# Transformer block: linear attention, MLP, top-8 mixture of experts, windowed attention

A Trainium2 kernel in raw Bass, and a series of changes to it. Each change is traced through the code, then its result is given.

The kernel loops over four rows of 1024 tokens, and each row passes through linear attention with an MLP, a mixture of experts, windowed attention and a second mixture of experts, in two groups of 512 tokens. The sync engine loads the weights and each row into `x_in` and stores `x_out`; the tensor engine fills eight PSUM banks by transposes and matmuls; the scalar engine copies banks out and applies the table functions; the vector engine does normalisation, routing and residual adds into `xs`; the `pool` engine builds constants and multiplies. Every engine runs its own stream, and semaphores alone order them. Their counts grow over all rows, so a threshold given by `after` is `row` times the increments per row plus a count within the row, plus one because the sync engine raises each such semaphore once at the start. Buffers with two slots are reused when a wait shows that the use two tiles earlier has ended.

## The inputs

The reference program's inputs, by name, type and shape:

~~~text
L0_attn_a_x: float32 [4, 1024, 128]
L0_attn_a_Wq: float32 [128, 128]
L0_attn_a_Wk: float32 [128, 128]
L0_attn_a_Wv: float32 [128, 128]
L0_attn_a_lambda_params: float32 [4]
L0_attn_a_g1: float32 [128]
L0_attn_a_g2: float32 [8]
L0_attn_a_g3: float32 [128]
L0_attn_a_W1: float32 [128, 128]
L0_attn_a_W2: float32 [128, 128]
L0_attn_b_w_qkv: float32 [384, 128]
L0_attn_b_w_out: float32 [128, 128]
L0_attn_b_b_out: float32 [128]
L0_ffn_gate_w: float32 [32, 128]
L0_ffn_gate_up_w: float32 [32, 128, 128]
L0_ffn_down_w: float32 [32, 128, 64]
~~~

## The kernel

This version passes the check below. Parts that the changes do not touch are left out, as marked.

~~~python
from contextlib import ExitStack
import numpy as np
import concourse.bass as bass
from concourse import mybir
F32 = mybir.dt.float32
F32R = mybir.dt.float32r
BF16 = mybir.dt.bfloat16
I32 = mybir.dt.int32
ALU = mybir.AluOpType
ACT = mybir.ActivationFunctionType
AX_X = mybir.AxisListType.X
P = 128
ROWS, SEQ, D = 4, 1024, 128
T = 4
GT = T * P
G = SEQ // GT
TILES = SEQ // P
STAGES = 4 * G
H, HD = 16, 8
HALF = HD // 2
NE, ED = 32, 64
TOP = 8
CH = NE * ED // P
MOE = 2 * G
QB = 32
WIN = 64
KW = WIN + QB
HG = P // QB
NB = P // QB
NEG = -3.0e38
LN_EPS = 1e-5
RMS_EPS = float(np.finfo(np.float32).eps)
LAMBDA_INIT = 0.8 - 0.6 * float(np.exp(-0.3 * 0))
KV_SCALE = 1.0 / float(np.sqrt(D // 2))
Q_SCALE = 1.0 / float(np.sqrt(HD))
RSQRT_MAGIC = float(0x5F3759DF)
VECTOR_STEPS = 300
SCALAR_STEPS = 8
def hybrid_block(nc, x, wqkv_a, lam, g1, g2, g3, w1, w2, wqkv_b, wout, bout, wgate, wg, wu, wd, out):
    x_rows = x.rearrange("(r t p) d -> r p t d", r=ROWS, p=P)
    out_rows = out.rearrange("(r t p) d -> r p t d", r=ROWS, p=P)
    with ExitStack() as ctx:
        def sb(name, shape, dt=F32):
            return ctx.enter_context(nc.sbuf_tensor(name, shape, dt))
        def sem(name):
            return ctx.enter_context(nc.semaphore(name))
# ... lines 47 to 101 left out
        bank = [ctx.enter_context(nc.psum_tensor(f"bank{i}", [P, 512], F32)) for i in range(6)]
        sc4 = ctx.enter_context(nc.psum_tensor("bank67", [P, 2, 512], F32))
# ... lines 104 to 120 left out
        y_copied, y_turned = sem("y_copied"), sem("y_turned")
        q_ready, k_ready, q_masked, k_copied = sem("q_ready"), sem("k_ready"), sem("q_masked"), sem("k_copied")
        v_ready, v_copied, scores_ready, max_ready = (
            sem("v_ready"), sem("v_copied"), sem("scores_ready"), sem("max_ready"))
        probs_ready, inv_ready, probs_normed = sem("probs_ready"), sem("inv_ready"), sem("probs_normed")
        probsT_ready, probsT_by_act, probsT_by_dve = (
            sem("probsT_ready"), sem("probsT_by_act"), sem("probsT_by_dve"))
        mix_ready, mix_picked, proj_ready = sem("mix_ready"), sem("mix_picked"), sem("proj_ready")
        loads = [(qkv_a_w[:], wqkv_a), (w1_w[:], w1), (w2_w[:], w2), (qkv_b_w[:], wqkv_b), (out_w[:], wout),
                 (bout_row[:], bout.rearrange("(a n) -> a n", a=1)), (router_w[:], wgate),
                 (down_w[:], wd.rearrange("(c p) d -> p c d", p=P)),
                 (g1_col[:], g1.rearrange("(p a) -> p a", a=1)), (g2_row[:], g2.partition_broadcast(P)),
                 (g3_row[:], g3.partition_broadcast(P)), (lam_row[:], lam.partition_broadcast(P))]
        N_LOADS = len(loads)
        def after(row, per_row, n):
            return row * per_row + max(n, 0) + 1
        block = ctx.enter_context(nc.Block())
        @block.sync
        def _(sp):
            for started in (attnT_copied, attnT_ready, attn_added, attn_ready, combT_copied, combT_ready, comb_ready, down_done,
                      elu_ready, eneg_ready, expd_ready, gate_ready, gated_ready, gelu_ready, hid_gated, hid_ready,
                      inv_ready, k_copied, k_ready, kv_summed, kv_terms_ready, logits_ready, max_ready, mix_picked,
                      mix_ready, mlp_ready, probsT_by_act, probsT_by_dve, probsT_ready, probs_normed, probs_ready,
                      proj_ready, q_masked, q_ready, qkv_ready, residual_done, scores_ready, shifted_ready, silu_ready,
                      spread_ready, up_ready, v_copied, v_ready, x_loaded, x_stored, y_copied, y_turned, zT_copied,
                      zT_ready, z_ready, zlo_ready):
                sp.sem_inc(started, 1)
            for dst, src in loads:
                sp.dma_start(dst, src).then_inc(weights_in, 16)
            sp.dma_start(stage_w[:], wg).then_inc(weights_in, 16)
            sp.wait_ge(const_ready, 2)
            sp.dma_start(stage_w[:], wu).then_inc(weights_in, 16)
            with sp.Fori(0, ROWS) as row:
                sp.wait_ge(attn_added, after(row, G, 0))
                sp.dma_start(x_in[:], x_rows[row]).then_inc(x_loaded, 16)
                sp.wait_ge(residual_done, after(row, STAGES, STAGES))
                sp.dma_start(out_rows[row], x_out[:]).then_inc(x_stored, 16)
            sp.wait_ge(x_stored, ROWS * 16 + 1)
        @block.gpsimd
        def _(pool):
            n = [0]
            def step(ins):
                n[0] += 1
                ins.then_inc(pool_const, 1)
                pool.wait_ge(pool_const, n[0])
            step(pool.memset(ident[:], 0.0))
            step(pool.memset(ident_bf[:], 0.0))
            for t in (ident, ident_bf):
                step(pool.affine_select(out=t[:], in_=t[:], compare_op=ALU.not_equal, fill=1.0, base=0,
                                        pattern=[[-1, P]], channel_multiplier=1))
            step(pool.memset(ones_row[:], 1.0))
            step(pool.memset(head_bits[:], 1.0))
            step(pool.affine_select(out=head_bits[:], in_=head_bits[:], compare_op=ALU.is_ge, fill=0.0, base=0,
                                    pattern=[[-HG * HD, HG], [-HD, HG]], channel_multiplier=1))
            step(pool.affine_select(out=head_bits[:], in_=head_bits[:], compare_op=ALU.is_ge, fill=0.0,
                                    base=HD - 1, pattern=[[HG * HD, HG], [HD, HG]], channel_multiplier=-1))
            step(pool.memset(window[:], 0.0))
            for j in range(HG):
                rows = window[QB * j:QB * (j + 1)]
                step(pool.affine_select(out=rows, in_=rows, compare_op=ALU.is_gt, fill=NEG, base=0,
                                        pattern=[[0, 2], [0, NB], [1, KW]], channel_multiplier=-1))
                step(pool.affine_select(out=rows, in_=rows, compare_op=ALU.is_ge, fill=NEG, base=WIN,
                                        pattern=[[0, 2], [0, NB], [-1, KW]], channel_multiplier=1))
            for b in range(WIN // QB):
                step(pool.memset(window[:, 0, b, 0:WIN - QB * b], NEG))
            step(pool.memset(expert_sel[:], 0.0))
            for part in range(3):
                step(pool.affine_select(out=expert_sel[:], in_=expert_sel[:], compare_op=ALU.not_equal,
                                        fill=1.0, base=-NE * part, pattern=[[-1, NE], [0, ED]],
                                        channel_multiplier=1))
            step(pool.memset(seqT[:, 0:WIN], 0.0))
            step(pool.memset(keysT[:, 0:WIN], 0.0))
            pool.memset(kv_coef[:], KV_SCALE).then_inc(const_ready, 1)
            with pool.Fori(0, ROWS) as row:
                for g in range(G):
                    for t in range(T):
                        i = T * g + t
                        pool.wait_ge(elu_ready, after(row, TILES, i + 1))
                        pool.wait_ge(kv_summed, after(row, TILES, i - 1))
                        k = elu[:, t % 2, D:2 * D].rearrange("p (h e) -> p e h", e=HD)
                        v = qkv[:, t % 2, 2 * D:3 * D].rearrange("p (h d) -> p d h", d=HD)
                        pool.tensor_tensor(
                            kv_terms[:, t % 2].rearrange("p (e d h) -> p e d h", e=HD, d=HD),
                            k.unsqueeze(2).broadcast_to([P, HD, HD, H]),
                            v.unsqueeze(1).broadcast_to([P, HD, HD, H]), ALU.mult).then_inc(kv_terms_ready, 1)
                    pool.wait_ge(attn_ready, after(row, G, g + 1))
                    pool.wait_ge(x_loaded, after(row, 16, 16))
                    if g == 0:
                        pool.wait_ge(residual_done, after(row, STAGES, 0))
                    pool.tensor_tensor(xs[:, T * g:T * g + T], x_in[:, T * g:T * g + T], attn_sum[:],
                                       ALU.add).then_inc(attn_added, 1)
                for i in range(TILES):
                    pool.wait_ge(inv_ready, after(row, TILES, i + 1))
                    pr = probs[:, i % 2]
                    pool.tensor_tensor(pr, pr, prob_inv[:, i % 2].unsqueeze(2).broadcast_to([P, NB * HG, KW]),
                                       ALU.mult).then_inc(probs_normed, 1)
        @block.scalar
        def _(act):
            act.wait_ge(weights_in, 16 * (N_LOADS + 1))
            act.wait_ge(setup_step, 1)
            act.activation(lam_exp[:], lam_prod[:], ACT.Exp).then_inc(setup_step, 1)
            with act.Fori(0, ROWS) as row:
                n_step = [0]
                def step(ins):
                    n_step[0] += 1
                    ins.then_inc(scalar_step, 1)
                    act.wait_ge(scalar_step, row * SCALAR_STEPS + n_step[0])
                for g in range(G):
                    act.wait_ge(zT_ready, after(row, STAGES, g + 1))
                    act.wait_ge(qkv_ready, after(row, TILES, T * g))
                    act.activation(zT[:], bank[7], ACT.Copy).then_inc(zT_copied, 1)
                    for t in range(T):
                        i = T * g + t
                        act.wait_ge(qkv_ready, after(row, TILES, i + 1))
                        act.wait_ge(kv_terms_ready, after(row, TILES, i - 1))
                        act.activation(qkv[:, t % 2], bank[t % 2][:, 0:3 * D], ACT.Copy)
                        step(act.activation(eneg[:, t % 2], bank[t % 2][:, 0:2 * D], ACT.Relu, scale=-1.0))
                        act.activation(eneg[:, t % 2], eneg[:, t % 2], ACT.Exp, scale=-1.0).then_inc(eneg_ready, 1)
                    act.wait_ge(attnT_ready, after(row, G, g + 1))
                    act.activation(attnT[:], bank[6], ACT.Copy).then_inc(attnT_copied, 1)
                    act.wait_ge(hid_ready, after(row, G, g + 1))
                    act.activation(hidT[:], bank[5][:], ACT.Gelu).then_inc(gelu_ready, 1)
                def experts(f, k):
                    act.wait_ge(zT_ready, after(row, STAGES, k + 1))
                    act.wait_ge(up_ready, after(row, MOE * CH, f * CH))
                    act.activation(z_hi[:], bank[7], ACT.Copy).then_inc(zT_copied, 1)
                    act.wait_ge(shifted_ready, after(row, MOE, f + 1))
                    act.activation(expd[:], shifted[:], ACT.Exp).then_inc(expd_ready, 1)
                    for c in range(CH):
                        if c == 2:
                            act.wait_ge(combT_ready, after(row, MOE, f + 1))
                            act.activation(combT[:], bank[7][0:3 * NE, 0:GT // 2].bitcast(BF16),
                                           ACT.Copy).then_inc(combT_copied, 1)
                        n = f * CH + c
                        act.wait_ge(gate_ready, after(row, MOE * CH, n + 1))
                        act.wait_ge(gated_ready, after(row, MOE * CH, n - 1))
                        act.activation(silu[:, c % 2], bank[c % 2][:], ACT.Silu).then_inc(silu_ready, 1)
                    act.wait_ge(down_done, after(row, MOE * CH, f * CH + CH))
                    act.activation(yT[:], bank[6], ACT.Copy).then_inc(y_copied, 1)
                for g in range(G):
                    experts(g, G + g)
                for g in range(G):
                    act.wait_ge(zT_ready, after(row, STAGES, 2 * G + g + 1))
                    act.activation(seqT[:, WIN + GT * g:WIN + GT * (g + 1)], bank[7], ACT.Copy).then_inc(zT_copied, 1)
                    act.wait_ge(q_ready, after(row, G, g + 1))
                    act.wait_ge(scores_ready, after(row, TILES, T * g))
                    for j in range(HG):
                        a = act.activation(qm[:, :, j, :], bank[6].rearrange("p (b q) -> p b q", q=QB),
                                           ACT.Copy, scale=q_mask[:, j:j + 1])
                    a.then_inc(q_masked, 1)
                    act.wait_ge(k_ready, after(row, G, g + 1))
                    act.activation(keysT[:, WIN + GT * g:WIN + GT * (g + 1)], bank[7], ACT.Copy).then_inc(k_copied, 1)
                    def transposed(i):
                        for b in range(0, NB, 2):
                            act.wait_ge(probsT_ready, after(row, TILES * NB, i * NB + b + 1))
                            act.wait_ge(mix_ready, after(row, TILES, i))
                            act.activation(probsT[:, b], bank[4 + b % 2][0:KW, :], ACT.Copy).then_inc(probsT_by_act, 1)
                    for t in range(T):
                        i = T * g + t
                        act.wait_ge(v_ready, after(row, TILES, i + 1))
                        act.wait_ge(mix_ready, after(row, TILES, i - 1))
                        act.activation(vals[:, i % 2], bank[7][0:KW, :], ACT.Copy).then_inc(v_copied, 1)
                        act.wait_ge(max_ready, after(row, TILES, i + 1))
                        act.wait_ge(probsT_ready, after(row, TILES * NB, (i - 1) * NB))
                        for hg in range(HG):
                            for b in range(NB):
                                m = hg * NB + b
                                a = act.activation(probs[:, i % 2, m], bank[hg][:, b * KW:(b + 1) * KW], ACT.Exp,
                                                   bias=neg_max[:, i % 2, m:m + 1],
                                                   accum_out=prob_sum[:, i % 2, m:m + 1])
                        a.then_inc(probs_ready, 1)
                        if t:
                            transposed(i - 1)
# ... lines 294 to 298 left out
        def _(dve):
# ... lines 300 to 305 left out
            dve.wait_ge(setup_step, 2)
            dve.tensor_tensor(gate_lo[:], stage_w[:], gate_hi[:], ALU.subtract).then_inc(const_ready, 1)
            dve.tensor_tensor(router_lo[:], router_w[:], router_hi[:], ALU.subtract)
            dve.wait_ge(weights_in, 16 * (N_LOADS + 2))
# ... lines 310 to 315 left out
            dve.wait_ge(setup_step, 6)
            dve.wait_ge(const_ready, 2)
            dve.tensor_scalar(kv_coef[:, HALF * HD:], kv_coef[:, HALF * HD:], lam_diff[:, 0:1], None, ALU.mult)
            dve.tensor_scalar(g2_row[:], g2_row[:], 1.0 - LAMBDA_INIT, None, ALU.mult)
            dve.tensor_reduce(head_mask[:], head_bits[:].rearrange("p g j -> p j g"), AX_X, ALU.add).then_inc(setup_step, 1)
            dve.wait_ge(setup_step, 7)
            dve.tensor_scalar(q_mask[:], head_mask[:], Q_SCALE, None, ALU.mult).then_inc(const_ready, 1)
            dve.wait_ge(const_ready, 3)
            with dve.Fori(0, ROWS) as row:
                n_step = [0]
                def mark(ins):
                    n_step[0] += 1
                    ins.then_inc(vector_step, 1)
                def settle():
                    dve.wait_ge(vector_step, row * VECTOR_STEPS + n_step[0])
                def step(ins):
                    mark(ins)
                    settle()
                def carry():
                    dve.memset(wait_carrier[:], 0.0)
                def inv_sqrt(y, v, tmp):
                    step(dve.tensor_single_scalar(tmp.bitcast(I32), v.bitcast(I32), 1, ALU.arith_shift_right))
                    step(dve.tensor_scalar(y.bitcast(I32), tmp.bitcast(I32), -1.0, RSQRT_MAGIC, ALU.mult, ALU.add))
                    for _ in range(3):
                        step(dve.tensor_tensor(tmp, y, y, ALU.mult))
                        step(dve.scalar_tensor_tensor(out=tmp, in0=tmp, scalar=-0.5, in1=v, op0=ALU.mult,
                                                      op1=ALU.mult))
                        step(dve.scalar_tensor_tensor(out=y, in0=tmp, scalar=1.5, in1=y, op0=ALU.add,
                                                      op1=ALU.mult))
                def norm(src, g, k, with_rms):
                    for t in range(T):
                        ins = dve.bn_stats(stats[:, t], src[:, T * g + t])
                    step(ins)
                    carry()
                    for t in range(T):
                        ins = dve.bn_aggr(moments[:, t], stats[:, t])
                    step(ins)
                    step(dve.tensor_scalar(var_eps[:], moments[:, :, 1], LN_EPS, None, ALU.add))
                    inv_sqrt(rstd[:], var_eps[:], newton[:, 0:T])
                    if with_rms:
                        step(dve.tensor_tensor(msq[:], rstd[:], rstd[:], ALU.mult))
                        step(dve.tensor_tensor(msq[:], msq[:], moments[:, :, 1], ALU.mult))
                        step(dve.tensor_scalar(msq[:], msq[:], RMS_EPS, None, ALU.add))
                        inv_sqrt(rms[:], msq[:], newton[:, 0:T])
                        step(dve.tensor_tensor(rstd[:], rstd[:], rms[:], ALU.mult))
                    dve.wait_ge(zT_ready, after(row, STAGES, k))
                    for t in range(T):
                        ins = dve.tensor_scalar(z[:, t], src[:, T * g + t], moments[:, t, 0:1], rstd[:, t:t + 1],
                                                ALU.subtract, ALU.mult)
                    ins.then_inc(z_ready, 1)
                def elus(i):
                    dve.wait_ge(eneg_ready, after(row, TILES, i + 1))
                    dve.wait_ge(kv_terms_ready, after(row, TILES, i - 1))
                    dve.scalar_tensor_tensor(out=elu[:, i % 2], in0=eneg[:, i % 2], scalar=-1.0,
                                             in1=qkv[:, i % 2, 0:2 * D], op0=ALU.add, op1=ALU.max)\
                       .then_inc(elu_ready, 1)
                def attend(i):
                    dve.wait_ge(kv_terms_ready, after(row, TILES, i + 1))
                    dve.tensor_reduce(kv[:], kv_terms[:, i % 2].rearrange("p (c h) -> p c h", h=H), AX_X,
                                      ALU.add).then_inc(kv_summed, 1)
                    dve.wait_ge(kv_summed, after(row, TILES, i + 1))
                    step(dve.tensor_tensor(kv[:], kv[:], kv_coef[:], ALU.mult))
                    q = elu[:, i % 2, 0:D].rearrange("p (h e) -> p h e", e=HD)
                    kvT = kv[:].rearrange("p (e d) -> p d e", d=HD)
                    step(dve.tensor_tensor(w_terms[:].rearrange("p (h d e) -> p h d e", h=H, d=HD),
                                           q.unsqueeze(2).broadcast_to([P, H, HD, HD]),
                                           kvT.unsqueeze(1).broadcast_to([P, H, HD, HD]), ALU.mult))
                    mark(dve.tensor_reduce(attn[:, i % T], w_terms[:].rearrange("p (c e) -> p c e", e=HD), AX_X,
                                           ALU.add))
                for g in range(G):
                    dve.wait_ge(x_loaded, after(row, 16, 16))
                    norm(x_in, g, g, True)
                    elus(T * g)
                    for t in range(T):
                        if t + 1 < T:
                            elus(T * g + t + 1)
                        attend(T * g + t)
                    settle()
                    flat = "p t (h d) -> p (t h) d"
                    a3 = attn[:].rearrange(flat, d=HD)
                    step(dve.tensor_tensor(squares[:], attn[:], attn[:], ALU.mult))
                    step(dve.tensor_reduce(head_ms[:], squares[:].rearrange(flat, d=HD), AX_X, ALU.add))
                    step(dve.tensor_scalar(head_ms[:], head_ms[:], 1.0 / HD, RMS_EPS, ALU.mult, ALU.add))
                    inv_sqrt(head_rms[:], head_ms[:], newton[:])
                    step(dve.tensor_tensor(a3, a3, head_rms[:].unsqueeze(2).broadcast_to([P, T * H, HD]), ALU.mult))
                    step(dve.tensor_tensor(a3, a3, g2_row[:].unsqueeze(1).broadcast_to([P, T * H, HD]), ALU.mult))
# ... lines 402 to 407 left out
                    step(ins)
                    dve.wait_ge(attnT_ready, after(row, G, g))
                    dve.wait_ge(attn_added, after(row, G, g))
                    dve.tensor_tensor(attn_sum[:], attn[:], gain[:], ALU.mult).then_inc(attn_ready, 1)
                    dve.wait_ge(mlp_ready, after(row, G, g + 1))
                    dve.wait_ge(attn_added, after(row, G, g + 1))
                    xg = xs[:, T * g:T * g + T].rearrange("p t d -> p (t d)")
                    dve.tensor_tensor(xg, xg, bank[4][:], ALU.add).then_inc(residual_done, 1)
                def experts(f, g, k, dst):
                    dve.wait_ge(residual_done, after(row, STAGES, k - G + 1))
                    norm(xs, g, k, False)
                    dve.wait_ge(zT_copied, after(row, STAGES, k + 1))
                    dve.wait_ge(up_ready, after(row, MOE * CH, f * CH))
                    dve.tensor_tensor(z_lo[:], bank[7], z_hi[:], ALU.subtract).then_inc(zlo_ready, 1)
                    dve.wait_ge(logits_ready, after(row, MOE, f + 1))
                    step(dve.tensor_copy(logits[:].rearrange("p t e -> p (t e)"), bank[7][:, 0:T * NE]))
                    carry()
                    for t in range(T):
                        ins = dve.max(top[:, t], logits[:, t])
                    step(ins)
                    dve.tensor_tensor(shifted[:], logits[:], top[:, :, 0:1].broadcast_to([P, T, NE]),
                                      ALU.subtract).then_inc(shifted_ready, 1)
                    dve.wait_ge(expd_ready, after(row, MOE, f + 1))
                    carry()
                    for t in range(T):
                        ins = dve.max(top_exp[:, t], expd[:, t])
                    step(ins)
                    carry()
                    for t in range(T):
                        ins = dve.match_replace(replaced[:, t], top_exp[:, t], expd[:, t], -1.0)
                    mark(ins)
                    step(dve.tensor_reduce(top_sum[:], top_exp[:], AX_X, ALU.add))
                    mark(dve.reciprocal(top_inv[:], top_sum[:]))
                    step(dve.scalar_tensor_tensor(out=comb[:], in0=replaced[:], scalar=0.0, in1=expd[:],
                                                  op0=ALU.is_lt, op1=ALU.mult))
                    step(dve.tensor_tensor(comb[:], comb[:], top_inv[:].unsqueeze(2).broadcast_to([P, T, NE]),
                                           ALU.mult))
                    dve.wait_ge(combT_ready, after(row, MOE, f))
                    step(dve.tensor_copy(comb_parts[:, :, 0], comb[:]))
                    step(dve.tensor_tensor(comb_rest[:, 0], comb[:], comb_parts[:, :, 0], ALU.subtract))
                    step(dve.tensor_copy(comb_parts[:, :, 1], comb_rest[:, 0]))
                    step(dve.tensor_tensor(comb_rest[:, 1], comb_rest[:, 0], comb_parts[:, :, 1], ALU.subtract))
                    dve.tensor_copy(comb_parts[:, :, 2], comb_rest[:, 1]).then_inc(comb_ready, 1)
                    def gate(c):
                        n = f * CH + c
                        dve.wait_ge(silu_ready, after(row, MOE * CH, n + 1))
                        dve.wait_ge(up_ready, after(row, MOE * CH, n + 1))
                        dve.wait_ge(hid_gated, after(row, MOE * CH, n - 1))
                        dve.tensor_tensor(gated[:, c % 2], silu[:, c % 2], bank[2 + c % 2][:], ALU.mult)\
                           .then_inc(gated_ready, 1)
                    gate(0)
                    for c in range(CH):
                        n = f * CH + c
                        if c + 1 < CH:
                            gate(c + 1)
                        dve.wait_ge(gated_ready, after(row, MOE * CH, n + 1))
                        dve.wait_ge(spread_ready, after(row, MOE * CH, n + 1))
                        dve.wait_ge(down_done, after(row, MOE * CH, n - 1))
                        dve.tensor_tensor(hid[:, c % 2], gated[:, c % 2], bank[4 + c % 2][:], ALU.mult)\
                           .then_inc(hid_gated, 1)
                    dve.wait_ge(y_turned, after(row, MOE, f + 1))
                    if dst is x_out:
                        dve.wait_ge(x_stored, after(row, 16, 0))
                    flat = "p t d -> p (t d)"
                    dve.tensor_tensor(dst[:, T * g:T * g + T].rearrange(flat), xs[:, T * g:T * g + T].rearrange(flat),
                                      bank[7], ALU.add).then_inc(residual_done, 1)
                for g in range(G):
                    experts(g, g, G + g, xs)
                for g in range(G):
                    dve.wait_ge(residual_done, after(row, STAGES, G + g + 1))
                    norm(xs, g, 2 * G + g, False)
                    def finish(i):
                        for b in range(1, NB, 2):
                            dve.wait_ge(probsT_ready, after(row, TILES * NB, i * NB + b + 1))
                            dve.wait_ge(mix_ready, after(row, TILES, i))
                            dve.tensor_copy(probsT[:, b], bank[4 + b % 2][0:KW, :]).then_inc(probsT_by_dve, 1)
                        dve.wait_ge(mix_ready, after(row, TILES, i + 1))
                        if i % T == 0:
                            dve.wait_ge(proj_ready, after(row, G, i // T))
                        mix = bank[6].rearrange("p (b j q) -> p j b q", b=NB, j=HG)
                        part = lambda a: a.rearrange("p (b q) -> p b q", q=QB)
                        step(dve.tensor_scalar(part(mix_part[:, 0]), mix[:, 0], head_mask[:, 0:1], None, ALU.mult))
                        for j in range(1, HG):
# ... lines 491 to 495 left out
                            else:
                                ins.then_inc(mix_picked, 1)
                    for t in range(T):
                        i = T * g + t
                        dve.wait_ge(scores_ready, after(row, TILES, i + 1))
                        dve.wait_ge(probs_ready, after(row, TILES, i - 1))
                        for hg in range(HG):
                            ins = dve.tensor_reduce(neg_max[:, i % 2, hg * NB:(hg + 1) * NB],
                                                    bank[hg][:, 0:NB * KW].rearrange("p (b k) -> p b k", k=KW),
                                                    AX_X, ALU.max, negate=True)
                        ins.then_inc(max_ready, 1)
                        if t:
                            finish(i - 1)
                        dve.wait_ge(probs_ready, after(row, TILES, i + 1))
                        dve.reciprocal(prob_inv[:, i % 2], prob_sum[:, i % 2]).then_inc(inv_ready, 1)
                    finish(T * g + T - 1)
                    dve.wait_ge(proj_ready, after(row, G, g + 1))
                    xg = xs[:, T * g:T * g + T].rearrange("p t d -> p (t d)")
                    dve.tensor_tensor(xg, xg, bank[7], ALU.add).then_inc(residual_done, 1)
                for g in range(G):
                    experts(G + g, g, 3 * G + g, x_out)
                assert n_step[0] == VECTOR_STEPS, n_step[0]
        @block.tensor
        def _(pe):
            pe.wait_ge(const_ready, 3)
            pe.wait_ge(setup_step, 7)
            with pe.Fori(0, ROWS) as row:
                def turn(k):
                    pe.wait_ge(z_ready, after(row, STAGES, k + 1))
                    pe.wait_ge(residual_done, after(row, STAGES, k if k % G == 0 or k >= G else 0))
                    for t in range(T):
                        mm = pe.transpose(bank[7][:, P * t:P * (t + 1)], z[:, t], ident[:])
                    mm.then_inc(zT_ready, 1)
                for g in range(G):
                    if g:
                        pe.wait_ge(zT_copied, after(row, STAGES, g))
                    turn(g)
                    pe.wait_ge(zT_copied, after(row, STAGES, g + 1))
                    for t in range(T):
                        i = T * g + t
                        pe.wait_ge(eneg_ready, after(row, TILES, i - 1))
                        pe.matmul(bank[t % 2][:, 0:3 * D], zT[:, P * t:P * (t + 1)], qkv_a_w[:],
                                  start=True, stop=True).then_inc(qkv_ready, 1)
                    pe.wait_ge(attn_ready, after(row, G, g + 1))
                    for t in range(T):
                        mm = pe.transpose(bank[6][:, P * t:P * (t + 1)], attn_sum[:, t], ident[:])
                    mm.then_inc(attnT_ready, 1)
                    pe.wait_ge(attnT_copied, after(row, G, g + 1))
                    pe.matmul(bank[5][:], w1_w[:], attnT[:], start=True, stop=True).then_inc(hid_ready, 1)
                    pe.wait_ge(gelu_ready, after(row, G, g + 1))
                    pe.wait_ge(residual_done, after(row, STAGES, g))
                    for t in range(T):
                        mm = pe.matmul(bank[4][:, P * t:P * (t + 1)], hidT[:, P * t:P * (t + 1)], w2_w[:],
                                       start=True, stop=True)
                    mm.then_inc(mlp_ready, 1)
                def experts(f, k):
                    turn(k)
                    pe.wait_ge(zT_copied, after(row, STAGES, k + 1))
                    pe.wait_ge(zlo_ready, after(row, MOE, f + 1))
                    for t in range(T):
                        cols = slice(P * t, P * (t + 1))
                        for a, b, first, last in ((z_hi, router_hi, True, False), (z_hi, router_lo, False, False),
                                                  (z_lo, router_hi, False, True)):
                            mm = pe.matmul(bank[7][:, NE * t:NE * (t + 1)], a[:, cols], b[:], start=first, stop=last)
                    mm.then_inc(logits_ready, 1)
                    for s in range(CH + 2):
                        if s < CH:
# ... lines 563 to 571 left out
                        if s == 1:
                            pe.wait_ge(comb_ready, after(row, MOE, f + 1))
                            for t in range(T):
                                mm = pe.transpose(bank[7][0:3 * NE, P // 2 * t:P // 2 * (t + 1)].bitcast(BF16),
                                                  comb_parts[:, t].rearrange("p a e -> p (a e)"), ident_bf[:])
                            mm.then_inc(combT_ready, 1)
                        if 1 <= s <= CH:
                            n = f * CH + s - 1
# ... lines 580 to 665 left out
_NAMES = ("x", "wqkv_a", "lam", "g1", "g2", "g3", "w1", "w2", "wqkv_b", "wout", "bout", "wgate", "wg", "wu", "wd")
def kernel(L0_attn_a_x, L0_attn_a_Wq, L0_attn_a_Wk, L0_attn_a_Wv, L0_attn_a_lambda_params, L0_attn_a_g1,
# ... lines 668 to 684 left out
    for name, a in zip(_NAMES, arrays):
        a = np.ascontiguousarray(a)
        feeds[name] = a
        args.append(nc.dram_tensor(name, a.shape, mybir.dt.from_np(a.dtype), kind="ExternalInput").ap())
    args.append(nc.dram_tensor("out", (ROWS * SEQ, D), F32, kind="ExternalOutput").ap())
# ... lines 690 to 693 left out
~~~

## The check

Each version is built for the chip and then run in the instruction-level simulator with its race detector on. The run must end, and the outputs must be finite and agree with the reference within bounds. A version can fail by a data race (a PSUM bank conflict among them), a semaphore race, a deadlock, NaN or inf, wrong values, a read of memory that it has not written, or a refusal by the build. The simulator fills memory that was never written with NaN and refuses most reads of bytes that still belong to an earlier tile.

## Change 1, to the kernel above

~~~diff
--- before.py
+++ after.py
@@ -332,7 +332,7 @@
                     mark(ins)
                     settle()
                 def carry():
-                    dve.memset(wait_carrier[:], 0.0)
+                    dve.wait_ge(const_ready, 3)
                 def inv_sqrt(y, v, tmp):
                     step(dve.tensor_single_scalar(tmp.bitcast(I32), v.bitcast(I32), 1, ALU.arith_shift_right))
                     step(dve.tensor_scalar(y.bitcast(I32), tmp.bitcast(I32), -1.0, RSQRT_MAGIC, ALU.mult, ALU.add))
~~~

The change makes `carry()` issue `dve.wait_ge(const_ready, 3)` where it issued a memset of `wait_carrier`. Two things are to be checked: whether every `bn_aggr`, `max` and `match_replace` after `carry()` starts only once the preceding `settle()` or `expd_ready` wait has been met, and whether `const_ready` stands at three or more wherever `carry()` is called.

`step` attaches `then_inc(vector_step, 1)` to an instruction and then waits for `row * VECTOR_STEPS + n_step[0]`. In `norm` that wait covers the last of four `bn_stats`, and the other three stand ahead of it in the vector engine's strict FIFO queue. In `experts` it covers the copy into `logits`, and later the last `max` into `top_exp`; `expd_ready` has its own `dve.wait_ge`. Each of these waits still stands in the stream before `carry()`, so a further wait adds a condition and takes none away. The Trainium skill's page "VectorE: DVE Perf Modes" states that a semaphore by itself removes the stale same-engine read, so no memset is needed between. The memset had no `then_inc`, so the 300 counted steps per row stay as they were.

`const_ready` gets one from the `kv_coef` memset, one from `gate_lo` and one from `q_mask`. The vector engine passes `dve.wait_ge(const_ready, 3)` just before `with dve.Fori(0, ROWS) as row:`, and `carry()` is defined and called inside that loop. Increments only raise the count, so each new wait is met at once.

Verdict: it passes the check.

Result: the version passed the check.

## Change 2, to the kernel above

~~~diff
--- before.py
+++ after.py
@@ -421,14 +421,12 @@
                     dve.tensor_tensor(z_lo[:], bank[7], z_hi[:], ALU.subtract).then_inc(zlo_ready, 1)
                     dve.wait_ge(logits_ready, after(row, MOE, f + 1))
                     step(dve.tensor_copy(logits[:].rearrange("p t e -> p (t e)"), bank[7][:, 0:T * NE]))
-                    carry()
                     for t in range(T):
                         ins = dve.max(top[:, t], logits[:, t])
                     step(ins)
                     dve.tensor_tensor(shifted[:], logits[:], top[:, :, 0:1].broadcast_to([P, T, NE]),
                                       ALU.subtract).then_inc(shifted_ready, 1)
                     dve.wait_ge(expd_ready, after(row, MOE, f + 1))
-                    carry()
                     for t in range(T):
                         ins = dve.max(top_exp[:, t], expd[:, t])
                     step(ins)
~~~

The change removes the two `carry()` calls that stand before the `dve.max` loops in the vector engine's `experts`. Two things are to be checked: whether every `dve.max` into `top` still reads `logits` only after the `tensor_copy` that writes it has completed, and whether every `dve.max` into `top_exp` still reads `expd` only after `expd_ready` has reached its threshold.

The copy of `bank[7][:, 0:T * NE]` into `logits` is wrapped in `step`, which attaches `then_inc(vector_step, 1)` and waits in the same stream for that count. The four `dve.max(top[:, t], logits[:, t])` follow that wait in the strict FIFO queue, so the first of them starts after the copy has completed and the other three come later still. The Trainium skill's page "VectorE: DVE Perf Modes" says that a semaphore removes the stale same-engine read, without an instruction in between. The removed memset wrote only `wait_carrier` and raised no semaphore, so `n_step` still reaches 300.

`expd` is written by the scalar engine's `act.activation(expd[:], shifted[:], ACT.Exp).then_inc(expd_ready, 1)`, once per call of `experts`, four times a row. The vector engine's threshold is `after(row, MOE, f + 1)`, which is `row * 4 + f + 2` on a semaphore raised once at the start: exactly the increments up to this call. That wait now stands directly before the four `max` into `top_exp`, so none of them reads `expd` early. The later `match_replace` loop keeps its own `step` wait.

Verdict: it passes the check.

Result: the version passed the check.

## Change 3, to the kernel above

~~~diff
--- before.py
+++ after.py
@@ -133,7 +133,7 @@
                  (g3_row[:], g3.partition_broadcast(P)), (lam_row[:], lam.partition_broadcast(P))]
         N_LOADS = len(loads)
         def after(row, per_row, n):
-            return row * per_row + max(n, 0) + 1
+            return row * per_row + max(n, 0)
         block = ctx.enter_context(nc.Block())
         @block.sync
         def _(sp):
@@ -204,9 +204,9 @@
                             k.unsqueeze(2).broadcast_to([P, HD, HD, H]),
                             v.unsqueeze(1).broadcast_to([P, HD, HD, H]), ALU.mult).then_inc(kv_terms_ready, 1)
                     pool.wait_ge(attn_ready, after(row, G, g + 1))
-                    pool.wait_ge(x_loaded, after(row, 16, 16))
+                    pool.wait_ge(x_loaded, row * 16 + 16)
                     if g == 0:
-                        pool.wait_ge(residual_done, after(row, STAGES, 0))
+                        pool.wait_ge(residual_done, row * STAGES)
                     pool.tensor_tensor(xs[:, T * g:T * g + T], x_in[:, T * g:T * g + T], attn_sum[:],
                                        ALU.add).then_inc(attn_added, 1)
                 for i in range(TILES):
~~~

The change drops the `+ 1` from `after` and writes two `pool` thresholds as plain products, keeping the opening `sp.sem_inc(started, 1)` loop. Two things are to be checked: whether each wait through `after` passes only when the producer increment it stands for has occurred, and whether the `pool` waits on `x_loaded` and `residual_done` still order its accesses to `x_in` and `xs`.

`sp.sem_inc(started, 1)` still raises `zT_ready` to one, and `after(row, STAGES, g + 1)` in row 0, group 0 is now 1. After its setup `Exp` the scalar engine meets that wait with no transpose made, and the `qkv_ready` wait asks for 0. `act.activation(zT[:], bank[7], ACT.Copy)` then reads half of the tensor named `"bank67"`. Its data should come from the tensor engine's `turn(0)`, held behind `pe.wait_ge(setup_step, 7)` and `pe.wait_ge(const_ready, 3)`. The vector engine's setup reaches those counts only past `dve.wait_ge(setup_step, 2)`, which needs the scalar `Exp`, and past the `wu` load. The copy therefore reads PSUM that was never written.

The `pool` waits fall short too. `row * 16 + 16` on a semaphore starting at one is met by 15 of 16 increments, and `row * STAGES`, after row 0, by one stage too few. They come later: the load of `x_in` follows `sp.wait_ge(const_ready, 2)`, which needs `gate_lo`, itself behind that `Exp`. The `elu_ready` wait of the `pool` loop is also met early, so after its 25 awaited constant steps `pool` would read an unwritten `elu`, a failure of the same kind.

Verdict: it reads memory that it has not written, or goes out of bounds.

Result: the version read memory that it had not written, or went out of bounds.

~~~text
RuntimeError: Attempt to read data for psum tensor bank67 (id: 7) accessed memory that's uninitialized
~~~

## Change 4, to the kernel above

~~~diff
--- before.py
+++ after.py
@@ -383,7 +383,7 @@
                     mark(dve.tensor_reduce(attn[:, i % T], w_terms[:].rearrange("p (c e) -> p c e", e=HD), AX_X,
                                            ALU.add))
                 for g in range(G):
-                    dve.wait_ge(x_loaded, after(row, 16, 16))
+                    dve.wait_ge(x_loaded, row * 16 + 16)
                     norm(x_in, g, g, True)
                     elus(T * g)
                     for t in range(T):
~~~

The change sets the vector engine's `x_loaded` threshold before `norm(x_in, g, g, True)` to `row * 16 + 16` in place of `after(row, 16, 16)`. Two things are to be checked: whether that threshold, with `x_loaded` starting at one, is reached only when the row's whole load is in `x_in`, and whether in later rows it cannot be met by earlier rows' increments.

`x_loaded` is in the `started` list, so it stands at 1 before the first row's load. That load, `sp.dma_start(x_in[:], x_rows[row]).then_inc(x_loaded, 16)`, takes it from 1 to 17. In row 0 the vector engine now waits for `row * 16 + 16`, which is 16, and 16 is reached when 15 of the 16 increments have arrived. The Trainium skill's page "DMA: Bandwidth & Descriptors" says that up to 16 DMA engines finish independently, each posting its own increment after its own data, and that only the full 16 means that everything has landed. With 128 partitions the load uses all 16 engines, so one engine's share of `x_in` can be missing when `norm(x_in, g, g, True)` starts its `bn_stats`.

In row r the semaphore stands at `16 * r + 1` before the load, and the threshold is `16 * r + 16`. Earlier rows alone never meet it, but the same 15 increments of the current load do. The `pool` wait keeps the full count, yet it does not order the vector engine's `bn_stats` of the row's first group. The vector engine's wait can pass part-way through the DMA, on a chip as well.

Verdict: it fails with a semaphore race.

Result: the version failed with a semaphore race.

~~~text
SemaphoreRace: DVE (I-1095) waits for semaphore $101 x_loaded >= 16, which can be met part-way through SP (I-132) (incremented it to 17): on hardware the wait may pass before all of it has landed.
~~~

## Change 5, to the kernel above

~~~diff
--- before.py
+++ after.py
@@ -204,9 +204,9 @@
                             k.unsqueeze(2).broadcast_to([P, HD, HD, H]),
                             v.unsqueeze(1).broadcast_to([P, HD, HD, H]), ALU.mult).then_inc(kv_terms_ready, 1)
                     pool.wait_ge(attn_ready, after(row, G, g + 1))
-                    pool.wait_ge(x_loaded, after(row, 16, 16))
+                    pool.wait_ge(x_loaded, row * 16 + 16)
                     if g == 0:
-                        pool.wait_ge(residual_done, after(row, STAGES, 0))
+                        pool.wait_ge(residual_done, row * STAGES)
                     pool.tensor_tensor(xs[:, T * g:T * g + T], x_in[:, T * g:T * g + T], attn_sum[:],
                                        ALU.add).then_inc(attn_added, 1)
                 for i in range(TILES):
~~~

The change sets the `pool` thresholds on `x_loaded` and `residual_done` to `row * 16 + 16` and `row * STAGES` in place of the calls to `after`. Two things are to be checked: whether the `pool` add still reads `x_in` only after the row's load is complete, and whether it still writes `xs` only after the previous row's last `experts` has read it.

`x_loaded` starts at 1, so `row * 16 + 16` can be met by 15 of the load's 16 increments, and by itself this wait would not cover `x_in`. The line before it is `pool.wait_ge(attn_ready, after(row, G, g + 1))`. The vector engine raises `attn_ready` by the multiply into `attn_sum`, later in its stream than `dve.wait_ge(x_loaded, after(row, 16, 16))`, which still asks for `row * 16 + 17`. The `pool` add therefore runs only after the whole load has landed.

`residual_done` also starts at 1 and gains 8 per row, so `row * STAGES` can be met one stage early, before the previous row's last `experts` has read `xs`. In `turn(0)`, however, the tensor engine waits for `after(row, STAGES, 0)`, which is `row * 8 + 1`: all stages of the earlier rows. Its first `qkv_ready` matmul of the row follows in its stream. The scalar engine's `eneg_ready` needs that matmul, the vector engine's `elu_ready` needs `eneg_ready`, and `pool` waits for `elu_ready` before it reaches the add. The write of `xs` therefore follows that read.

Verdict: it passes the check.

Result: the version passed the check.
